# A change to a kernel

A Trainium2 kernel in raw Bass for eight cores. Each change is traced through the code before it is run; then its result is given, and at the end why.

## The inputs

From the reference program:

~~~python
kernel_name = 'mk_xattn_ffn_d1_seqx_r2_7c7620'
~~~

The reference program's inputs, by name, type and shape, before any split over the cores:

~~~text
x: float32 [4, 2048, 512]
ctx_1024: float32 [4, 77, 512]
fside_Bx16xSxS2_0: float32 [4, 16, 2048, 77]
L0_xattn_wq_w: float32 [512, 512]
L0_xattn_wk_w: float32 [512, 512]
L0_xattn_wv_w: float32 [512, 512]
L0_xattn_proj_w: float32 [512, 512]
L0_xattn_proj_b: float32 [512]
L0_ffn_w_fc: float32 [2048, 512]
L0_ffn_b_fc: float32 [2048]
L0_ffn_w_proj: float32 [512, 2048]
L0_ffn_b_proj: float32 [512]
~~~

## The kernel

This version passes the check below. Parts that the changes do not touch are left out, as marked.

~~~python
from contextlib import ExitStack
import numpy as np
import concourse.bass as bass
from concourse import mybir
ALU = mybir.AluOpType
ACT = mybir.ActivationFunctionType
AX_X = mybir.AxisListType.X
F32 = mybir.dt.float32
F32R = mybir.dt.float32r
BF16 = mybir.dt.bfloat16
I32 = mybir.dt.int32
CORES = 8
P = 128
HEADS = 16
EPS = 1e-5
BLOCK = 32
M_BITS = 3
EXPONENT = 0x7F800000
TINY = 2.0 ** -126
MAGIC = 1.5 * 2.0 ** (23 - M_BITS)
def at_least(eng, sem, value):
    if value > 0:
        eng.wait_ge(sem, value)
def xattn_ffn(nc, x, ctx_t, bias, wq, wk, wv, wp, proj_b, w_fc, b_fc, w_proj, b_proj, out, b_scratch):
    S, D = x.shape
    KEYS = ctx_t.shape[1]
    F = w_fc.shape[0]
    DC, FC = D // P, F // P
    HD = D // HEADS
    HG = P // HD
    G = HEADS // HG
    GK = HG * KEYS
    HH = HEADS // 2
    SC = HEADS * KEYS
    HK = HH * KEYS
    NPT = -(-HK // P)
    PR = -(-HK // NPT)
    STARTS = [min(c * PR, HK - PR) for c in range(NPT)]
    PIECES = [[c for c in range(NPT) if (STARTS[c] + PR > GK) == bool(part)] for part in range(2)]
    VD = HD + 1
    GV = HG * VD
    FIRST_HEAD = [STARTS[c] // KEYS for c in range(NPT)]
    HEADS_IN = [(STARTS[c] + PR - 1) // KEYS - FIRST_HEAD[c] + 1 for c in range(NPT)]
    HV = max(HEADS_IN)
    TILES = S // P
    QT = 4
    NB, XB = F // BLOCK, D // BLOCK
    B_FC, B_PROJ, B_OUT, BS = 0, F // D, F // D + 1, F // D + 2
    BR = BS * D // P
    WCH = F // D
    WCHUNKS = 2 * (F // (WCH * P))
    assert TILES == 2 * QT and G == 4 and WCH == 4 and HG * HD == P and WCHUNKS == 8
    stack = ExitStack()
    with stack:
        def sb(name, shape, dt):
            return stack.enter_context(nc.sbuf_tensor(name, shape, dt))
        def sem(name):
            return stack.enter_context(nc.semaphore(name))
        def by_block(ap, n):
            return ap.rearrange("p (n k) -> p n k", n=n)
        def spread(ap, n, k):
            return ap.unsqueeze(2).to_broadcast([P, n, k])
# ... lines 63 to 100 left out
        hq = sb("hq", [P, 2, F], BF16)
# ... lines 102 to 112 left out
        hmag = sb("hmag", [P, 2, NB], F32)
# ... lines 114 to 121 left out
        hq_t = prob[:].rearrange("p a b -> p (a b)")[:, 0:F].bitcast(BF16).rearrange("p (s c n) -> p s c n", s=2, c=FC)
# ... lines 123 to 126 left out
        psum = stack.enter_context(nc.psum_tensor("psum", [P, 8 * 512], F32))
        banks = psum[:].rearrange("p (b n) -> p b n", b=8)
        bank = [banks[:, b, :] for b in range(8)]
        TP_BANKS, AV_BANK, TO_BANK, PJ_BANK = (5, 4), 6, 4, 5
        K_BANK, V_BANK = 4, 6
# ... lines 132 to 151 left out
        s_done, biased, max_ready, exp_ready = sem("s_done"), sem("biased"), sem("max_ready"), sem("exp_ready")
        t2_done, prob_t_ready, av_done = sem("t2_done"), sem("prob_t_ready"), sem("av_done")
        rz_ready, o_ready, to_done = sem("rz_ready"), sem("o_ready"), sem("to_done")
        o_hi_ready, o_lo_ready, pj_done = sem("o_hi_ready"), sem("o_lo_ready"), sem("pj_done")
        x2_ready = sem("x2_ready")
        wchunk_loaded = [sem(f"wchunk_loaded{i}") for i in range(2)]
        wchunk_amax, wchunk_exp, wchunk_mag = sem("wchunk_amax"), sem("wchunk_exp"), sem("wchunk_mag")
        wchunk_sum, wchunk_q, wchunk_t, wchunk_out = sem("wchunk_sum"), sem("wchunk_q"), sem("wchunk_t"), sem("wchunk_out")
        ln2_stats, ln2_moments, ln2_ve, ln2_rstd = sem("ln2_stats"), sem("ln2_moments"), sem("ln2_ve"), sem("ln2_rstd")
        ln2_scales = sem("ln2_scales")
        xn2_ready, x_amax, x_exp, x_mag = sem("xn2_ready"), sem("x_amax"), sem("x_exp"), sem("x_mag")
        x_sum, xq_ready, t3_done, xq_t_ready = sem("x_sum"), sem("xq_ready"), sem("t3_done"), sem("xq_t_ready")
        u_done, gelu_ready, h_sum_pool = sem("u_done"), sem("gelu_ready"), sem("h_sum_pool")
        h_amax, h_exp, h_mag, h_sum = sem("h_amax"), sem("h_exp"), sem("h_mag"), sem("h_sum")
        hq_ready, t4_done, hq_t_ready = sem("hq_ready"), sem("t4_done"), sem("hq_t_ready")
        d_done, y_ready, y_stored = sem("d_done"), sem("y_ready"), sem("y_stored")
        Q_AT = {1: (0, 1), 2: (2, 3)}
        W_AT = {t: (t,) for t in range(TILES)}
        WQ_AT = {1: (2,), 2: (3, 4), 3: (5,), 4: (6,), 5: (7,)}
        NORM_AT = {4: (0,), 5: (1,)}
        PREP_AT = {6: (0, 1), 7: (2,)}
        WARM_UP = 48
        DVE_PARTS = [(0, 1)] * (TILES - 1) + [(0, 1, 2, 3)]
        POOL_PARTS = [(2, 3)] * (TILES - 1) + [()]
        def parts_before(parts, t, k):
            return sum(len(p) for p in parts[:t]) + parts[t].index(k)
        def chunks_before(step):
            return sum(len(c) for s, c in W_AT.items() if s < step)
        runs = []
        for c in range(NPT):
            i = STARTS[c] if c == 0 else STARTS[c - 1] + PR
            while i < STARTS[c] + PR:
                h, k = divmod(i, KEYS)
# ... lines 185 to 189 left out
        def _(sp):
            def load_x(t):
                sp.dma_start(x_all[:, t, :], x[t * P:(t + 1) * P, :]).then_inc(x_loaded[t], 16)
            def load_weight(dst, src, loaded):
                sp.dma_start(dst, src.rearrange("(r p) d -> p r d", p=P)).then_inc(loaded, 16)
            def load_b(src, first, n):
                rows = slice(first * (D // P), (first + n) * (D // P))
                sp.dma_start(b_raw[rows], src.rearrange("(r n) -> r n", n=P)).then_inc(b_loaded, 16)
            def place_b():
                sp.wait_ge(b_lo_ready, 1)
                sp.dma_start(b_scratch.rearrange("t (r n) -> r t n", n=P), b_terms).then_inc(b_stored, 16)
                sp.wait_ge(b_stored, 16)
                sp.wait_ge(zeroed, 8)
                sp.dma_start(b_rows[0:3 * BS, :], b_scratch.rearrange("t (s n) -> (t s) n", n=D)).then_inc(b_rows_ready, 16)
            def load_bias(t):
                at_least(sp, biased, 2 * (t - 1))
                sp.dma_start(bias_in[:, t % 2, :], bias[t * P:(t + 1) * P, :]).then_inc(bias_loaded[t % 2], 16)
            def load_chunk(c):
                at_least(sp, wchunk_q, c - 1)
                if c < WCHUNKS // 2:
                    src = w_fc[c * WCH * P:(c + 1) * WCH * P, :].rearrange("(r p) d -> p r d", p=P)
                    dst = hid[:, c % 2, :].rearrange("p (r d) -> p r d", r=WCH)
                else:
                    r = c - WCHUNKS // 2
                    src, dst = w_proj[r * P:(r + 1) * P, :], hid[:, c % 2, :]
                sp.dma_start(dst, src).then_inc(wchunk_loaded[c % 2], 16)
            def place_values():
                sp.wait_ge(v_rows_ready, 1)
                sp.wait_ge(zeroed, 7)
                for c, r, k, n, h, slot in runs[0::2]:
                    sp.dma_start(vals[r:r + n, c, slot], v_rows[k:k + n, h]).then_inc(vals_placed, 16)
            for t in range(QT):
                load_x(t)
            load_weight(ctx_sb[:], ctx_t, ctx_loaded)
            load_b(b_fc, B_FC, F // D)
            load_b(proj_b, B_PROJ, 1)
            load_b(b_proj, B_OUT, 1)
            load_weight(wk_raw, wk, wk_loaded)
            for i in range(2):
                part = slice(i * (D // 2), (i + 1) * (D // 2))
                load_weight(wq_raw[:, :, part], wq[:, part], wq_loaded[i])
            for t in range(QT, TILES):
                load_x(t)
            load_weight(wv_raw, wv, wv_loaded)
            load_bias(0)
            load_chunk(0)
            load_bias(1)
            load_chunk(1)
            load_weight(wp_raw, wp, wp_loaded)
            place_values()
            place_b()
            for t in range(2, TILES):
                load_bias(t)
                load_chunk(t)
            for t in range(TILES):
                sp.wait_ge(y_ready, t + 1)
                sp.dma_start(out[t * P:(t + 1) * P, :], x_all[:, t, :]).then_inc(y_stored, 16)
            sp.wait_ge(y_stored, 16 * TILES)
        @block.gpsimd
        def _(pool):
            nc.gpsimd.memset(eps[:], EPS).then_inc(zeroed, 1)
            nc.gpsimd.memset(neg_half[:], -0.5).then_inc(zeroed, 1)
            nc.gpsimd.memset(neg_one[:], -1.0).then_inc(zeroed, 1)
            nc.gpsimd.memset(ident[:], 0.0).then_inc(ident_zero, 1)
            nc.gpsimd.memset(ident_bf[:], 0.0).then_inc(ident_zero, 1)
            pool.wait_ge(ident_zero, 2)
            for m in (ident, ident_bf):
                nc.gpsimd.affine_select(out=m[:], in_=m[:], compare_op=ALU.not_equal, fill=1.0, base=0,
                                        pattern=[[-1, P]], channel_multiplier=1).then_inc(ident_ready, 1)
            def rstd1(pair):
                tiles = slice(pair * 2, (pair + 1) * 2)
                pool.wait_ge(ln1_moments, (pair + 1) * 2)
                nc.gpsimd.tensor_tensor(ve1[:, tiles], mv1[:, tiles, 1], eps[:], ALU.add).then_inc(ln1_ve, 1)
                pool.wait_ge(ln1_ve, pair + 1)
                nc.gpsimd.tensor_tensor(rs1[:, tiles], ve1[:, tiles], neg_half[:], ALU.pow).then_inc(ln1_rstd, 1)
            def place_values():
                pool.wait_ge(v_rows_ready, 1)
                for c, r, k, n, h, slot in runs[1::2]:
                    nc.gpsimd.dma_start(vals[r:r + n, c, slot], v_rows[k:k + n, h]).then_inc(vals_placed_pool, 16)
            def quantize_weights(c):
                w, magic = by_block(hid[:, c % 2, :], NB), spread(hmag[:, c % 2, :], NB, BLOCK)
                pool.wait_ge(wchunk_mag, c + 1)
                nc.gpsimd.tensor_tensor(w, w, magic, ALU.add).then_inc(wchunk_sum, 1)
                at_least(pool, wchunk_t, 2 * (c - 1))
                pool.wait_ge(wchunk_sum, c + 1)
                nc.gpsimd.tensor_tensor(by_block(hq[:, c % 2, :], NB), w, magic, ALU.subtract).then_inc(wchunk_q, 1)
            def place_pick():
                nc.gpsimd.memset(pick[:], 0.0).then_inc(pick_steps, 1)
                for term in range(3):
                    pool.wait_ge(pick_steps, term + 1)
                    nc.gpsimd.affine_select(out=pick[:], in_=pick[:], compare_op=ALU.not_equal, fill=1.0,
                                            base=-BS * term, pattern=[[-1, BS], [0, P]],
                                            channel_multiplier=1).then_inc(pick_steps, 1)
            def split_b():
                pool.wait_ge(b_loaded, 3 * 16)
                nc.gpsimd.tensor_copy(b_terms[:, 0, :], b_raw).then_inc(b_hi_ready, 1)
                pool.wait_ge(b_hi_ready, 1)
                nc.gpsimd.tensor_tensor(b_rest, b_raw, b_terms[:, 0, :], ALU.subtract).then_inc(b_rest_ready, 1)
                pool.wait_ge(b_rest_ready, 1)
                nc.gpsimd.tensor_copy(b_terms[:, 1, :], b_rest).then_inc(b_mid_ready, 1)
                pool.wait_ge(b_mid_ready, 1)
                nc.gpsimd.tensor_tensor(b_terms[:, 2, :], b_rest, b_terms[:, 1, :], ALU.subtract).then_inc(b_lo_ready, 1)
            def rstd2(t):
                col = slice(t, t + 1)
                pool.wait_ge(ln2_moments, t + 1)
                nc.gpsimd.tensor_tensor(ve2[:, col], mv2[:, t, 1:2], eps[:, 0:1], ALU.add).then_inc(ln2_ve, 1)
                nc.gpsimd.tensor_tensor(nm2[:, col], mv2[:, t, 0:1], neg_one[:], ALU.mult)
                pool.wait_ge(ln2_ve, t + 1)
                nc.gpsimd.tensor_tensor(rs2[:, col], ve2[:, col], neg_half[:, 0:1], ALU.pow).then_inc(ln2_rstd, 1)
                pool.wait_ge(ln2_rstd, t + 1)
                nc.gpsimd.tensor_tensor(nmr2[:, col], nm2[:, col], rs2[:, col], ALU.mult).then_inc(ln2_scales, 1)
            def quantize_x(t):
                pool.wait_ge(x_sum, t + 1)
                at_least(pool, t3_done, t - 1)
                nc.gpsimd.tensor_tensor(by_block(xq[:, t % 2, :], XB), by_block(xn2[:, t % 2, :], XB),
                                        spread(xmag[:, t % 2, :], XB, BLOCK), ALU.subtract).then_inc(xq_ready, 1)
# ... lines 306 to 317 left out
            quantize_weights(0)
            pool.wait_ge(wp_hi_ready, 1)
            nc.gpsimd.tensor_tensor(wp_lo[:], wp_raw, wp_hi[:].bitcast(F32), ALU.subtract).then_inc(wp_lo_ready, 1)
            quantize_weights(1)
            for t in range(TILES):
                for s in PREP_AT.get(t, ()):
                    quantize_x(s)
                for c in WQ_AT.get(t, ()):
                    quantize_weights(c)
                if t >= 2:
                    rstd2(t - 2)
            def hidden_sums(t):
                pool.wait_ge(h_mag, t + 1)
                for k in POOL_PARTS[t]:
                    rows = by_block(hid_slot[t % 3][:, k * D:(k + 1) * D], XB)
                    nc.gpsimd.tensor_tensor(rows, rows, spread(hmag[:, t % 2, k * XB:(k + 1) * XB], XB, BLOCK),
                                            ALU.add).then_inc(h_sum_pool, 1)
            def quantize_hidden(t):
                at_least(pool, t4_done, 2 * (t - 1))
                for k in range(4):
                    if k in DVE_PARTS[t]:
                        pool.wait_ge(h_sum, parts_before(DVE_PARTS, t, k) + 1)
                    else:
                        pool.wait_ge(h_sum_pool, parts_before(POOL_PARTS, t, k) + 1)
                    part = slice(k * D, (k + 1) * D)
                    nc.gpsimd.tensor_tensor(by_block(hq[:, t % 2, part], XB), by_block(hid_slot[t % 3][:, part], XB),
                                            spread(hmag[:, t % 2, k * XB:(k + 1) * XB], XB, BLOCK),
                                            ALU.subtract).then_inc(hq_ready, 1)
            for t in range(1, TILES + 1):
                hidden_sums(t - 1)
                quantize_hidden(t - 1)
# ... lines 349 to 354 left out
        def _(act):
            def evacuate_xn(t):
                act.wait_ge(t1_done, t + 1)
                at_least(act, q_done, t // QT * G)
                cols = slice(t % QT * P, (t % QT + 1) * P)
                nc.scalar.copy(xn_hi[:, :, cols], bank[T1_BANKS[t]].rearrange("p (c n) -> p c n", c=DC)
                               ).then_inc(xn_hi_ready, 1)
            def evacuate_q(half, g, b):
                act.wait_ge(q_done, half * G + g + 1)
                nc.scalar.copy(q_hi[:, half, g, :], bank[b]).then_inc(q_hi_ready, 1)
            def exponentials(t, first, groups):
                for g in range(first, first + groups):
                    act.wait_ge(max_ready, 2 * t + g // 2 + 1)
                    for h in range(g * HG, (g + 1) * HG):
                        part = prob[:, t % 2, h * KEYS:(h + 1) * KEYS]
                        last = nc.scalar.activation(part, part, ACT.Exp, bias=nmx[:, t % 2, h:h + 1])
                    last.then_inc(exp_ready, 1)
            def evacuate_probs(t, g):
                if g == 0:
                    at_least(act, av_done, 2 * t)
                act.wait_ge(t2_done, G * t + g + 1)
                pieces = PIECES[g % 2]
                nc.scalar.copy(prob_t[0:PR, g // 2, pieces[0]:pieces[-1] + 1, :].rearrange("p c n -> p (c n)"),
                               bank[TP_BANKS[g % 2]][0:PR, 0:len(pieces) * P]).then_inc(prob_t_ready, 1)
            def evacuate_o(t):
                act.wait_ge(to_done, t + 1)
                at_least(act, pj_done, t)
                nc.scalar.copy(o_hi[:].rearrange("p a b -> p (a b)"), bank[TO_BANK]).then_inc(o_hi_ready, 1)
            def evacuate_weights(c):
                for hf in range(2):
                    act.wait_ge(wchunk_t, 2 * c + hf + 1)
                    src = bank[2 + hf].bitcast(BF16)
                    if c < WCHUNKS // 2:
                        act.wait_ge(v_done, 1)
                        dst = wfc_t[:].rearrange("p k (c r m) -> p c r k m", r=WCH, m=P)[:, c, 2 * hf:2 * hf + 2]
                        src = src.rearrange("p (r k m) -> p r k m", r=2, k=DC)
                    else:
                        act.wait_ge(wp_lo_ready, 1)
                        r = c - WCHUNKS // 2
                        dst = wpj_t[:, hf * (FC // 2):(hf + 1) * (FC // 2), r * P:(r + 1) * P]
                        src = src.rearrange("p (k m) -> p k m", m=P)
                    nc.scalar.copy(dst, src).then_inc(wchunk_out, 1)
            def normalize2(t):
                act.wait_ge(ln2_scales, t + 1)
                at_least(act, xq_ready, t - 1)
                nc.scalar.activation(xn2[:, t % 2, :], x_all[:, t, :], ACT.Identity, bias=nmr2[:, t:t + 1],
                                     scale=rs2[:, t:t + 1]).then_inc(xn2_ready, 1)
            def evacuate_xq(t):
                act.wait_ge(t3_done, t + 1)
                at_least(act, u_done, 4 * (t - 1))
                nc.scalar.copy(xq_t[:, t % 2].rearrange("p a b -> p (a b)"),
                               bank[T3_BANKS[t]].bitcast(BF16)[:, 0:D]).then_inc(xq_t_ready, 1)
            def gelu(t, k):
                part = hid_slot[t % 3][:, k * D:(k + 1) * D]
                act.wait_ge(u_done, 4 * t + k + 1)
                at_least(act, hq_ready, 4 * (t - 2))
                nc.scalar.activation(part, bank[k], ACT.Gelu).then_inc(gelu_ready, 1)
            def evacuate_hq(t, hf):
                act.wait_ge(t4_done, 2 * t + hf + 1)
                at_least(act, d_done, t - 1)
                nc.scalar.copy(hq_t[:, t % 2, hf * (FC // 2):(hf + 1) * (FC // 2), :].rearrange("p a b -> p (a b)"),
                               bank[T4_BANK + hf].bitcast(BF16)).then_inc(hq_t_ready, 1)
            def upper_wq(i):
                part = slice(i * (D // 2), (i + 1) * (D // 2))
                act.wait_ge(wq_loaded[i], 16)
                nc.scalar.copy(wq_hi[:, :, part], wq_raw[:, :, part]).then_inc(wq_hi_ready, 1)
            for t in range(QT):
                evacuate_xn(t)
            upper_wq(0)
            act.wait_ge(k_done, 1)
            act.wait_ge(zeroed, 4)
            for h in range(HG):
                rows = slice(h * HD, (h + 1) * HD)
# ... lines 428 to 432 left out
            evacuate_q(0, 1, 1)
            act.wait_ge(zeroed, 6)
            act.wait_ge(v_done, 1)
            nc.scalar.copy(v_rows[0:KEYS, :, :, 0:HD], bank[V_BANK][0:KEYS, :].rearrange("k (f h d) -> k h f d", f=2, h=HH)
                           ).then_inc(v_rows_ready, 1)
# ... lines 438 to 441 left out
            for t in range(QT, TILES):
                evacuate_xn(t)
            act.wait_ge(wp_loaded, 16)
            nc.scalar.copy(wp_hi[:], wp_raw).then_inc(wp_hi_ready, 1)
            for t in range(TILES):
# ... lines 447 to 449 left out
                if t == 0:
                    exponentials(t, 2, 2)
                elif t == 1:
                    exponentials(t, 3, 1)
                elif last:
                    gelu(0, 0)
                    gelu(0, 1)
                evacuate_probs(t, 2)
                if last:
                    gelu(0, 2)
                evacuate_probs(t, 3)
                if last:
                    gelu(0, 3)
                if more:
                    exponentials(t + 1, 0, 2)
                for g in Q_AT.get(t, ()):
                    evacuate_q(1, g, g % 2)
                if last:
                    evacuate_xq(1)
                for c in W_AT.get(t, ()):
                    evacuate_weights(c)
                if t == 0:
                    evacuate_o(t)
                if more:
                    exponentials(t + 1, 2, 1)
                for s in NORM_AT.get(t, ()):
                    normalize2(s)
                if t == TILES - 2:
                    evacuate_xq(0)
                if t >= 1:
                    evacuate_o(t)
                if 1 <= t < TILES - 1:
                    exponentials(t + 1, 3, 1)
                if t == TILES - 2:
                    normalize2(2)
            for t in range(1, TILES + 2):
                if t + 2 < TILES:
                    normalize2(t + 2)
                for hf in range(2):
                    if t == 2 and hf == 0:
                        evacuate_hq(0, 0)
                        evacuate_hq(0, 1)
                    elif 2 < t < TILES or t >= TILES and hf == 1:
                        evacuate_hq(t - 2, hf)
                    if t < TILES:
                        gelu(t, 2 * hf)
                        gelu(t, 2 * hf + 1)
                    if t + 1 < TILES and hf == 0:
                        evacuate_xq(t + 1)
                    if t in (TILES - 1, TILES) and hf == 1:
                        evacuate_hq(t - 1, 0)
        @block.vector
        def _(dve):
            def moments1(pair):
                tiles = (2 * pair, 2 * pair + 1)
                for t in tiles:
                    dve.wait_ge(x_loaded[t], 16)
                    nc.vector.bn_stats(st1[:, t, :], x_all[:, t, :]).then_inc(ln1_stats, 1)
                for t in tiles:
                    dve.wait_ge(ln1_stats, t + 1)
                    nc.vector.bn_aggr(mv1[:, t, :], st1[:, t, :]).then_inc(ln1_moments, 1)
            def normalize1(t):
                dve.wait_ge(ln1_rstd, t // 2 + 1)
                at_least(dve, t1_done, t - QT + 1)
                nc.vector.tensor_scalar(xn[:, t % QT, :], x_all[:, t, :], mv1[:, t, 0:1], rs1[:, t:t + 1],
                                        ALU.subtract, ALU.mult).then_inc(xn_ready, 1)
            def lower_xn(t):
                cols = slice(t % QT * P, (t % QT + 1) * P)
                dve.wait_ge(xn_hi_ready, t + 1)
                nc.vector.tensor_tensor(xn_lo[:, :, cols], bank[T1_BANKS[t]].rearrange("p (c n) -> p c n", c=DC),
                                        xn_hi[:, :, cols].bitcast(F32), ALU.subtract).then_inc(xn_lo_ready, 1)
            def lower_wq(i):
                part = slice(i * (D // 2), (i + 1) * (D // 2))
                dve.wait_ge(wq_hi_ready, i + 1)
                nc.vector.tensor_tensor(wq_lo[:, :, part], wq_raw[:, :, part], wq_hi[:, :, part].bitcast(F32),
                                        ALU.subtract).then_inc(wq_lo_ready, 1)
            def lower_q(half, g, b):
                dve.wait_ge(q_hi_ready, half * G + g + 1)
                nc.vector.tensor_tensor(q_lo[half][:, g], bank[b].rearrange("p (t n) -> p t n", n=P),
                                        q_hi[:, half, g, :].bitcast(F32).rearrange("p (t n) -> p t n", n=P),
                                        ALU.subtract).then_inc(q_lo_ready, 1)
            def bias_added(t, hf):
                cols = slice(hf * HH * KEYS, (hf + 1) * HH * KEYS)
                dve.wait_ge(bias_loaded[t % 2], 16 * (t // 2 + 1))
                dve.wait_ge(s_done, 2 * t + hf + 1)
                at_least(dve, t2_done, G * (t - 1))
                nc.vector.tensor_tensor(prob[:, t % 2, cols].rearrange("p (g n) -> p g n", g=2),
                                        banks[:, 2 * hf:2 * hf + 2, 0:GK],
                                        bias_in[:, t % 2, cols].rearrange("p (g n) -> p g n", g=2),
                                        ALU.add).then_inc(biased, 1)
            def maxima(t, hf):
                cols = slice(hf * HH * KEYS, (hf + 1) * HH * KEYS)
                dve.wait_ge(biased, 2 * t + hf + 1)
                nc.vector.tensor_reduce(nmx[:, t % 2, hf * HH:(hf + 1) * HH],
                                        prob[:, t % 2, cols].rearrange("p (h k) -> p h k", h=HH),
                                        AX_X, ALU.max, negate=True).then_inc(max_ready, 1)
            def normalize_o(t):
                dve.wait_ge(av_done, 2 * t + 2)
                sums = rz[:].rearrange("p (b h) -> p b h", b=2)
                nc.vector.reciprocal(sums, av[:, :, :, HD]).then_inc(rz_ready, 1)
                dve.wait_ge(rz_ready, t + 1)
                at_least(dve, to_done, t)
                if t == 0:
                    dve.wait_ge(b_stored, 16)
                nc.vector.tensor_tensor(o_rows[:].rearrange("p (b h d) -> p b h d", b=2, h=HH), av[:, :, :, 0:HD],
                                        sums.unsqueeze(3).to_broadcast([P, 2, HH, HD]), ALU.mult).then_inc(o_ready, 1)
            def lower_o(t):
                dve.wait_ge(o_hi_ready, t + 1)
                nc.vector.tensor_tensor(o_lo[:].rearrange("p a b -> p (a b)"), bank[TO_BANK],
                                        o_hi[:].rearrange("p a b -> p (a b)").bitcast(F32),
                                        ALU.subtract).then_inc(o_lo_ready, 1)
            def residual(t):
                dve.wait_ge(pj_done, t + 1)
                nc.vector.tensor_tensor(x_all[:, t, :], bank[PJ_BANK], x_all[:, t, :], ALU.add).then_inc(x2_ready, 1)
            def weight_maxima(c, hf):
                half = slice(hf * (F // 2), (hf + 1) * (F // 2))
                dve.wait_ge(wchunk_loaded[c % 2], 16 * (c // 2 + 1))
                nc.vector.tensor_reduce(ham[:, hf * (NB // 2):(hf + 1) * (NB // 2)], by_block(hid[:, c % 2, half], NB // 2),
                                        AX_X, ALU.max, apply_absolute_value=True).then_inc(wchunk_amax, 1)
            def scale_weights(c):
                dve.wait_ge(wchunk_amax, 2 * c + 2)
                nc.vector.tensor_scalar(hexp, ham[:].bitcast(I32), EXPONENT, None,
                                        ALU.bitwise_and).then_inc(wchunk_exp, 1)
                dve.wait_ge(wchunk_exp, c + 1)
                at_least(dve, wchunk_q, c - 1)
                nc.vector.tensor_scalar(hmag[:, c % 2, :], ham[:], TINY, MAGIC,
                                        ALU.max, ALU.mult).then_inc(wchunk_mag, 1)
            def stats2(t):
                dve.wait_ge(x2_ready, t + 1)
                nc.vector.bn_stats(st2[:, t, :], x_all[:, t, :]).then_inc(ln2_stats, 1)
            def moments2(t):
                dve.wait_ge(ln2_stats, t + 1)
                nc.vector.bn_aggr(mv2[:, t, :], st2[:, t, :]).then_inc(ln2_moments, 1)
            def maxima_x(t):
                dve.wait_ge(xn2_ready, t + 1)
                nc.vector.tensor_reduce(xam[:, t % 2, :], by_block(xn2[:, t % 2, :], XB), AX_X, ALU.max,
                                        apply_absolute_value=True).then_inc(x_amax, 1)
            def exponents_x(t):
                dve.wait_ge(x_amax, t + 1)
                nc.vector.tensor_scalar(xex[:, t % 2, :], xam[:, t % 2, :].bitcast(I32), EXPONENT, None,
                                        ALU.bitwise_and).then_inc(x_exp, 1)
            def constants_x(t):
                dve.wait_ge(x_exp, t + 1)
                nc.vector.tensor_scalar(xmag[:, t % 2, :], xex[:, t % 2, :].bitcast(F32), TINY, MAGIC, ALU.max,
                                        ALU.mult).then_inc(x_mag, 1)
            def sums_x(t):
                dve.wait_ge(x_mag, t + 1)
                rows = by_block(xn2[:, t % 2, :], XB)
                nc.vector.tensor_tensor(rows, rows, spread(xmag[:, t % 2, :], XB, BLOCK), ALU.add).then_inc(x_sum, 1)
            def maxima_h(t, hf):
                half = slice(hf * (F // 2), (hf + 1) * (F // 2))
                dve.wait_ge(gelu_ready, 4 * t + 2 * hf + 2)
                nc.vector.tensor_reduce(ham[:, hf * (NB // 2):(hf + 1) * (NB // 2)],
                                        by_block(hid_slot[t % 3][:, half], NB // 2), AX_X, ALU.max,
                                        apply_absolute_value=True).then_inc(h_amax, 1)
            def exponents_h(t):
                dve.wait_ge(h_amax, 2 * t + 2)
                nc.vector.tensor_scalar(hexp, ham[:].bitcast(I32), EXPONENT, None,
                                        ALU.bitwise_and).then_inc(h_exp, 1)
            def constants_h(t):
                dve.wait_ge(h_exp, t + 1)
                nc.vector.tensor_scalar(hmag[:, t % 2, :], ham[:], TINY, MAGIC, ALU.max,
                                        ALU.mult).then_inc(h_mag, 1)
            def sums_h(t, k):
                dve.wait_ge(h_mag, t + 1)
                rows = by_block(hid_slot[t % 3][:, k * D:(k + 1) * D], XB)
                nc.vector.tensor_tensor(rows, rows, spread(hmag[:, t % 2, k * XB:(k + 1) * XB], XB, BLOCK),
                                        ALU.add).then_inc(h_sum, 1)
            def result(t):
                dve.wait_ge(d_done, t + 1)
                nc.vector.tensor_tensor(x_all[:, t, :], bank[D_BANKS[t % 2]], x_all[:, t, :], ALU.add).then_inc(y_ready, 1)
            for pair in range(QT // 2):
                moments1(pair)
            for t in range(QT):
# ... lines 624 to 655 left out
            for t in range(TILES):
# ... lines 657 to 680 left out
                for c in early:
                    weight_maxima(c, 0)
                    weight_maxima(c, 1)
                    scale_weights(c)
                if late and not early:
                    weight_maxima(late, 0)
                if t >= 1:
# ... lines 688 to 698 left out
                    exponents_h(0)
                    constants_h(0)
                    for k in DVE_PARTS[0]:
                        sums_h(0, k)
                if t >= 1:
                    residual(t - 1)
                lower_o(t)
                for step in (maxima_x, exponents_x, constants_x, sums_x):
                    for s in tiles[1:]:
                        step(s)
            stats2(TILES - 2)
            moments2(TILES - 2)
            for t in range(1, TILES + 3):
                prep = t + 2 < TILES
                quantized = 1 <= t - 1 < TILES
                if quantized:
                    maxima_h(t - 1, 0)
                    maxima_h(t - 1, 1)
                if prep:
                    maxima_x(t + 2)
                if quantized:
                    exponents_h(t - 1)
                if prep:
                    exponents_x(t + 2)
                if quantized:
                    constants_h(t - 1)
                if prep:
                    constants_x(t + 2)
                if quantized:
                    sums_h(t - 1, DVE_PARTS[t - 1][0])
                if t == 1:
                    residual(TILES - 1)
                if 3 <= t < TILES:
                    result(t - 3)
                if t == 1:
                    stats2(TILES - 1)
                if quantized:
                    for k in DVE_PARTS[t - 1][1:]:
                        sums_h(t - 1, k)
                if t == 1:
                    moments2(TILES - 1)
                if prep:
                    sums_x(t + 2)
                if t >= TILES:
                    result(t - 3)
        @block.tensor
        def _(pe):
            def transpose_xn(t):
                pe.wait_ge(xn_ready, t + 1)
                for c in range(DC):
                    last = nc.tensor.transpose(bank[T1_BANKS[t]][:, c * P:(c + 1) * P], xn[:, t % QT, c * P:(c + 1) * P], ident[:])
                last.then_inc(t1_done, 1)
            def queries(half, g, b):
                pe.wait_ge(xn_hi_ready, (half + 1) * QT)
                if half == 0:
                    pe.wait_ge(xn_lo_ready, g + 1)
                out_rows = slice(g * P, (g + 1) * P)
# ... lines 756 to 765 left out
            def scores(t, hf):
                half, i = t // QT, t % QT
                rows = slice(i * P, (i + 1) * P)
                at_least(pe, biased, 2 * (t - 1) + hf + 1)
                if hf == 1:
                    at_least(pe, wchunk_out, 2 * chunks_before(t - 1))
                pe.wait_ge(q_lo_ready, 2 * G if half else 2 * hf + 2 if t == 0 else G if t < 3 else G + 2)
                for g in (2 * hf, 2 * hf + 1):
                    dst = bank[g][:, 0:GK]
# ... lines 775 to 778 left out
            def transpose_probs(t, g):
                pe.wait_ge(exp_ready, G * t + g + 1)
                if g == 0:
                    at_least(pe, x2_ready, t - 1)
                elif g == 1:
                    at_least(pe, o_lo_ready, t)
                else:
                    pe.wait_ge(prob_t_ready, G * t + g - 1)
                for i, c in enumerate(PIECES[g % 2]):
                    first = g // 2 * HK + STARTS[c]
                    last = nc.tensor.transpose(bank[TP_BANKS[g % 2]][0:PR, i * P:(i + 1) * P],
                                               prob[:, t % 2, first:first + PR], ident[:])
                last.then_inc(t2_done, 1)
            def products(t, g):
                if g == 0:
                    at_least(pe, o_ready, t)
                pe.wait_ge(prob_t_ready, G * t + g + 1)
                for c in PIECES[g % 2]:
                    heads = slice(FIRST_HEAD[c] * VD, (FIRST_HEAD[c] + HEADS_IN[c]) * VD)
                    last = nc.tensor.matmul(bank[AV_BANK + g // 2][:, heads], prob_t[0:PR, g // 2, c, :],
                                            vals[0:PR, c, 0:HEADS_IN[c], g // 2, :],
                                            start=c == 0, stop=c == NPT - 1, skip_group_check=True)
                if g % 2:
                    last.then_inc(av_done, 1)
            def transpose_o(t):
                pe.wait_ge(o_ready, t + 1)
                for g in range(G):
                    last = nc.tensor.transpose(bank[TO_BANK][:, g * P:(g + 1) * P], o_rows[:, g * P:(g + 1) * P], ident[:])
                last.then_inc(to_done, 1)
            def project_upper(t):
                pe.wait_ge(o_hi_ready, t + 1)
                at_least(pe, x2_ready, t)
                nc.tensor.matmul(bank[PJ_BANK], pick[:, B_PROJ, :], b_rows[:], start=True, stop=False)
                for g in range(G):
                    nc.tensor.matmul(bank[PJ_BANK], o_hi[:, g, :], wp_hi[:, g, :], start=False, stop=False)
                    nc.tensor.matmul(bank[PJ_BANK], o_hi[:, g, :], wp_lo[:, g, :], start=False, stop=False)
            def project_lower(t):
                pe.wait_ge(o_lo_ready, t + 1)
                for g in range(G):
                    last = nc.tensor.matmul(bank[PJ_BANK], o_lo[:, g, :], wp_hi[:, g, :], start=False, stop=g == G - 1)
                last.then_inc(pj_done, 1)
            def transpose_weights(c):
                pe.wait_ge(wchunk_q, c + 1)
                for hf in range(2):
                    at_least(pe, wchunk_out, 2 * (c - 1) + hf + 1)
                    for i in range(FC // 2):
                        m = hf * (FC // 2) + i
                        last = nc.tensor.transpose(bank[2 + hf].bitcast(BF16)[:, i * P:(i + 1) * P],
                                                   hq[:, c % 2, m * P:(m + 1) * P], ident_bf[:])
                    last.then_inc(wchunk_t, 1)
            def transpose_xq(t):
                pe.wait_ge(xq_ready, t + 1)
                if t >= 2:
                    pe.wait_ge(xq_t_ready, t)
                    if T3_BANKS[t] == 0:
                        pe.wait_ge(gelu_ready, 4 * (t - 1) + 1)
                    else:
                        pe.wait_ge(x2_ready, TILES)
                for c in range(DC):
                    last = nc.tensor.transpose(bank[T3_BANKS[t]].bitcast(BF16)[:, c * P:(c + 1) * P],
                                               xq[:, t % 2, c * P:(c + 1) * P], ident_bf[:])
                last.then_inc(t3_done, 1)
            def hidden(t, k):
                at_least(pe, gelu_ready, 4 * (t - 1) + k + 1)
                nc.tensor.matmul(bank[k], pick[:, B_FC + k, :], b_rows[:], start=True, stop=False)
                for c in range(DC):
                    last = nc.tensor.matmul(bank[k], xq_t[:, t % 2, c, :], wfc_t[:, c, k * D:(k + 1) * D],
                                            start=False, stop=c == DC - 1)
                last.then_inc(u_done, 1)
            def transpose_hq(t, hf):
                pe.wait_ge(hq_ready, 4 * t + 2 * hf + 2)
                at_least(pe, hq_t_ready, 2 * (t - 1) + hf + 1)
                for i in range(FC // 2):
                    m = hf * (FC // 2) + i
                    last = nc.tensor.transpose(bank[T4_BANK + hf].bitcast(BF16)[:, i * P:(i + 1) * P],
                                               hq[:, t % 2, m * P:(m + 1) * P], ident_bf[:])
                last.then_inc(t4_done, 1)
            def second_product(t, hf):
                if hf == 0:
                    at_least(pe, y_ready, t - 1)
                    nc.tensor.matmul(bank[D_BANKS[t % 2]], pick[:, B_OUT, :], b_rows[:], start=True, stop=False)
                pe.wait_ge(hq_t_ready, 2 * t + hf + 1)
                for c in range(hf * (FC // 2), (hf + 1) * (FC // 2)):
                    last = nc.tensor.matmul(bank[D_BANKS[t % 2]], hq_t[:, t % 2, c, :], wpj_t[:, c, :],
                                            start=False, stop=c == FC - 1)
                if hf == 1:
                    last.then_inc(d_done, 1)
            pe.wait_ge(ident_ready, 2)
            for i in range(WARM_UP):
                nc.tensor.transpose(bank[V_BANK].bitcast(BF16)[:, 0:P], ident_bf[:], ident_bf[:])
            for t in range(QT):
                transpose_xn(t)
            pe.wait_ge(ctx_loaded, 16)
            pe.wait_ge(wk_loaded, 16)
# ... lines 873 to 902 left out
            for t in range(TILES):
# ... lines 904 to 911 left out
                elif t + 1 < TILES:
                    scores(t + 1, 1)
                    transpose_probs(t, 1)
                else:
                    pe.wait_ge(biased, 2 * TILES)
                    pe.wait_ge(wchunk_out, 2 * (WCHUNKS - 1))
                    pe.wait_ge(xq_t_ready, 1)
                    hidden(0, 0)
                    transpose_probs(t, 0)
                    hidden(0, 1)
                    transpose_probs(t, 1)
                    hidden(0, 2)
                    hidden(0, 3)
                products(t, 0)
                if t == 0:
# ... lines 927 to 933 left out
                if t + 1 < TILES:
                    pe.wait_ge(biased, 2 * (t + 2))
                else:
                    pe.wait_ge(gelu_ready, 4)
                    transpose_xq(1)
                for g in Q_AT.get(t, ()):
                    queries(1, g, g % 2)
                for c in W_AT.get(t, ()):
                    transpose_weights(c)
                if t >= 1:
                    pe.wait_ge(wp_lo_ready, 1)
                    pe.wait_ge(b_rows_ready, 16)
                    pe.wait_ge(pick_steps, 4)
                    project_upper(t - 1)
                    project_lower(t - 1)
                if t == TILES - 2:
                    transpose_xq(0)
                transpose_o(t)
            for t in range(1, TILES + 2):
                if t == 2:
                    transpose_hq(0, 0)
                    transpose_hq(0, 1)
                if t < TILES:
                    pe.wait_ge(xq_t_ready, t + 1)
                    hidden(t, 0)
                    hidden(t, 1)
                if 2 < t < TILES:
                    transpose_hq(t - 2, 0)
                if t < TILES:
                    if t == 1:
                        project_upper(TILES - 1)
                        project_lower(TILES - 1)
                        transpose_xq(t + 1)
                        pe.wait_ge(wchunk_out, 2 * WCHUNKS)
                    hidden(t, 2)
                    hidden(t, 3)
                if t > 2:
                    transpose_hq(t - 2, 1)
                if 1 < t < TILES - 1:
                    transpose_xq(t + 1)
                if t >= 2:
                    second_product(t - 2, 0)
                if t in (TILES - 1, TILES):
                    transpose_hq(t - 1, 0)
                if t >= 2:
                    second_product(t - 2, 1)
def build_program(shapes):
    nc = bass.Bass("TRN2", target_bir_lowering=False)
    args = [nc.dram_tensor(name, shape, F32, kind="ExternalInput").ap() for name, shape in shapes]
    out = nc.dram_tensor("out", shapes[0][1], F32, kind="ExternalOutput").ap()
    (terms,), (hidden_terms,) = shapes[7][1], shapes[9][1]
    b_scratch = nc.dram_tensor("b_scratch", (3, hidden_terms + 2 * terms), BF16, kind="Internal").ap()
    xattn_ffn(nc, *args, out, b_scratch)
    return nc
def kernel(x, ctx_1024, fside_Bx16xSxS2_0, L0_xattn_wq_w, L0_xattn_wk_w, L0_xattn_wv_w, L0_xattn_proj_w,
           L0_xattn_proj_b, L0_ffn_w_fc, L0_ffn_b_fc, L0_ffn_w_proj, L0_ffn_b_proj):
    from concourse.bass_utils import run_bass_kernel_spmd
    x, ctx, bias = np.asarray(x), np.asarray(ctx_1024), np.asarray(fside_Bx16xSxS2_0)
# ... lines 992 to 1000 left out
    for core in range(CORES):
# ... lines 1002 to 1009 left out
~~~

## The check

Each version is built for the chip and then run in the instruction-level simulator with its race detector on. The run must end, and the outputs must be finite and agree with the reference within bounds. A version can fail by a data race, a semaphore race, a deadlock, NaN or inf, wrong values, a read of memory that it has not written, or a refusal by the build. The simulator fills memory that was never written with NaN and refuses most reads of bytes that still belong to an earlier tile.

## Change 1, to the kernel above

~~~diff
--- before.py
+++ after.py
@@ -164,6 +164,7 @@
         u_done, gelu_ready, h_sum_pool = sem("u_done"), sem("gelu_ready"), sem("h_sum_pool")
         h_amax, h_exp, h_mag, h_sum = sem("h_amax"), sem("h_exp"), sem("h_mag"), sem("h_sum")
         hq_ready, t4_done, hq_t_ready = sem("hq_ready"), sem("t4_done"), sem("hq_t_ready")
+        hq_t_landed = [[sem(f"hq_t_landed{i}_{hf}") for hf in range(2)] for i in range(2)]
         d_done, y_ready, y_stored = sem("d_done"), sem("y_ready"), sem("y_stored")
         Q_AT = {1: (0, 1), 2: (2, 3)}
         W_AT = {t: (t,) for t in range(TILES)}
@@ -241,9 +242,23 @@
             for t in range(2, TILES):
                 load_bias(t)
                 load_chunk(t)
-            for t in range(TILES):
+            def transpose_hidden(t):
+                at_least(sp, d_done, t - 1)
+                for hf in range(2):
+                    sp.wait_ge(hq_ready, 4 * t + 2 * hf + 2)
+                    sp.dma_start_transpose(hq_t[:, t % 2, hf * (FC // 2):(hf + 1) * (FC // 2), :],
+                                           hq[:, t % 2, hf * (F // 2):(hf + 1) * (F // 2)]
+                                           ).then_inc(hq_t_landed[t % 2][hf], 16)
+            def store(t):
                 sp.wait_ge(y_ready, t + 1)
                 sp.dma_start(out[t * P:(t + 1) * P, :], x_all[:, t, :]).then_inc(y_stored, 16)
+            sp.wait_ge(t2_done, G * TILES)
+            for t in range(TILES - 1):
+                transpose_hidden(t)
+                if t >= 3:
+                    store(t - 3)
+            for t in range(TILES - 4, TILES):
+                store(t)
             sp.wait_ge(y_stored, 16 * TILES)
         @block.gpsimd
         def _(pool):
@@ -333,7 +348,9 @@
                     nc.gpsimd.tensor_tensor(rows, rows, spread(hmag[:, t % 2, k * XB:(k + 1) * XB], XB, BLOCK),
                                             ALU.add).then_inc(h_sum_pool, 1)
             def quantize_hidden(t):
-                at_least(pool, t4_done, 2 * (t - 1))
+                if t >= 2:
+                    for hf in range(2):
+                        pool.wait_ge(hq_t_landed[t % 2][hf], 16 * (t // 2))
                 for k in range(4):
                     if k in DVE_PARTS[t]:
                         pool.wait_ge(h_sum, parts_before(DVE_PARTS, t, k) + 1)
@@ -410,7 +427,7 @@
                 at_least(act, hq_ready, 4 * (t - 2))
                 nc.scalar.activation(part, bank[k], ACT.Gelu).then_inc(gelu_ready, 1)
             def evacuate_hq(t, hf):
-                act.wait_ge(t4_done, 2 * t + hf + 1)
+                act.wait_ge(t4_done, hf + 1)
                 at_least(act, d_done, t - 1)
                 nc.scalar.copy(hq_t[:, t % 2, hf * (FC // 2):(hf + 1) * (FC // 2), :].rearrange("p a b -> p (a b)"),
                                bank[T4_BANK + hf].bitcast(BF16)).then_inc(hq_t_ready, 1)
@@ -482,22 +499,17 @@
                     exponentials(t + 1, 3, 1)
                 if t == TILES - 2:
                     normalize2(2)
-            for t in range(1, TILES + 2):
+            for t in range(1, TILES):
                 if t + 2 < TILES:
                     normalize2(t + 2)
-                for hf in range(2):
-                    if t == 2 and hf == 0:
-                        evacuate_hq(0, 0)
-                        evacuate_hq(0, 1)
-                    elif 2 < t < TILES or t >= TILES and hf == 1:
-                        evacuate_hq(t - 2, hf)
-                    if t < TILES:
-                        gelu(t, 2 * hf)
-                        gelu(t, 2 * hf + 1)
-                    if t + 1 < TILES and hf == 0:
-                        evacuate_xq(t + 1)
-                    if t in (TILES - 1, TILES) and hf == 1:
-                        evacuate_hq(t - 1, 0)
+                gelu(t, 0)
+                gelu(t, 1)
+                if t + 1 < TILES:
+                    evacuate_xq(t + 1)
+                gelu(t, 2)
+                gelu(t, 3)
+            for hf in range(2):
+                evacuate_hq(TILES - 1, hf)
         @block.vector
         def _(dve):
             def moments1(pair):
@@ -608,6 +620,7 @@
                                         ALU.bitwise_and).then_inc(h_exp, 1)
             def constants_h(t):
                 dve.wait_ge(h_exp, t + 1)
+                at_least(dve, hq_ready, 4 * (t - 1))
                 nc.vector.tensor_scalar(hmag[:, t % 2, :], ham[:], TINY, MAGIC, ALU.max,
                                         ALU.mult).then_inc(h_mag, 1)
             def sums_h(t, k):
@@ -708,7 +721,7 @@
                         step(s)
             stats2(TILES - 2)
             moments2(TILES - 2)
-            for t in range(1, TILES + 3):
+            for t in range(1, TILES + 4):
                 prep = t + 2 < TILES
                 quantized = 1 <= t - 1 < TILES
                 if quantized:
@@ -728,8 +741,8 @@
                     sums_h(t - 1, DVE_PARTS[t - 1][0])
                 if t == 1:
                     residual(TILES - 1)
-                if 3 <= t < TILES:
-                    result(t - 3)
+                if 4 <= t <= TILES:
+                    result(t - 4)
                 if t == 1:
                     stats2(TILES - 1)
                 if quantized:
@@ -739,8 +752,8 @@
                     moments2(TILES - 1)
                 if prep:
                     sums_x(t + 2)
-                if t >= TILES:
-                    result(t - 3)
+                if t > TILES:
+                    result(t - 4)
         @block.tensor
         def _(pe):
             def transpose_xn(t):
@@ -847,7 +860,6 @@
                 last.then_inc(u_done, 1)
             def transpose_hq(t, hf):
                 pe.wait_ge(hq_ready, 4 * t + 2 * hf + 2)
-                at_least(pe, hq_t_ready, 2 * (t - 1) + hf + 1)
                 for i in range(FC // 2):
                     m = hf * (FC // 2) + i
                     last = nc.tensor.transpose(bank[T4_BANK + hf].bitcast(BF16)[:, i * P:(i + 1) * P],
@@ -857,7 +869,10 @@
                 if hf == 0:
                     at_least(pe, y_ready, t - 1)
                     nc.tensor.matmul(bank[D_BANKS[t % 2]], pick[:, B_OUT, :], b_rows[:], start=True, stop=False)
-                pe.wait_ge(hq_t_ready, 2 * t + hf + 1)
+                if t < TILES - 1:
+                    pe.wait_ge(hq_t_landed[t % 2][hf], 16 * (t // 2 + 1))
+                else:
+                    pe.wait_ge(hq_t_ready, hf + 1)
                 for c in range(hf * (FC // 2), (hf + 1) * (FC // 2)):
                     last = nc.tensor.matmul(bank[D_BANKS[t % 2]], hq_t[:, t % 2, c, :], wpj_t[:, c, :],
                                             start=False, stop=c == FC - 1)
@@ -949,34 +964,29 @@
                 if t == TILES - 2:
                     transpose_xq(0)
                 transpose_o(t)
-            for t in range(1, TILES + 2):
-                if t == 2:
-                    transpose_hq(0, 0)
-                    transpose_hq(0, 1)
-                if t < TILES:
-                    pe.wait_ge(xq_t_ready, t + 1)
-                    hidden(t, 0)
-                    hidden(t, 1)
-                if 2 < t < TILES:
-                    transpose_hq(t - 2, 0)
-                if t < TILES:
-                    if t == 1:
-                        project_upper(TILES - 1)
-                        project_lower(TILES - 1)
-                        transpose_xq(t + 1)
-                        pe.wait_ge(wchunk_out, 2 * WCHUNKS)
-                    hidden(t, 2)
-                    hidden(t, 3)
-                if t > 2:
-                    transpose_hq(t - 2, 1)
+            for t in range(1, TILES):
+                pe.wait_ge(xq_t_ready, t + 1)
+                hidden(t, 0)
+                hidden(t, 1)
+                if t == 1:
+                    project_upper(TILES - 1)
+                    project_lower(TILES - 1)
+                    transpose_xq(t + 1)
+                    pe.wait_ge(wchunk_out, 2 * WCHUNKS)
+                hidden(t, 2)
+                hidden(t, 3)
                 if 1 < t < TILES - 1:
                     transpose_xq(t + 1)
-                if t >= 2:
-                    second_product(t - 2, 0)
-                if t in (TILES - 1, TILES):
-                    transpose_hq(t - 1, 0)
-                if t >= 2:
-                    second_product(t - 2, 1)
+                if t >= 3:
+                    second_product(t - 3, 0)
+                    second_product(t - 3, 1)
+            for t in range(TILES - 3, TILES - 1):
+                second_product(t, 0)
+                second_product(t, 1)
+            for hf in range(2):
+                transpose_hq(TILES - 1, hf)
+            for hf in range(2):
+                second_product(TILES - 1, hf)
 def build_program(shapes):
     nc = bass.Bass("TRN2", target_bir_lowering=False)
     args = [nc.dram_tensor(name, shape, F32, kind="ExternalInput").ap() for name, shape in shapes]
~~~

### Trace

**Step 1. The hunks in order.**
- Four semaphores `hq_t_landed[slot][hf]` are added.
- SP gains `transpose_hidden(t)` for t = 0..6: a DMA transpose of `hq[:, t % 2, half]` into `hq_t[:, t % 2, half]`. A wait on `t2_done` stands before it, and the stores are interleaved.
- Pool `quantize_hidden` waits on `hq_t_landed` instead of `t4_done`.
- ACT `evacuate_hq` waits `t4_done >= hf + 1`, and its loop shrinks to one evacuation, tile 7.
- DVE `constants_h` gains `at_least(dve, hq_ready, 4 * (t - 1))`. `result` moves one trip later, and the loop ends at t = 11.
- PE `transpose_hq` loses its `hq_t_ready` wait and `second_product` waits on the new semaphores. The loop runs products three tiles behind, with tile 7 at the end.

**Step 2. Is the DMA transpose legal?** The source is bf16 [128, 1024] in SBUF. The destination is `hq_t[:, t % 2, 0:8, :]`, that is [128, 8, 128] bf16, in SBUF. The Trainium skill's DMA page asks for HWDGE, an SBUF destination, a 2-byte dtype, a partition dim that is a multiple of 16 and 32-byte alignment. SP is HWDGE, bf16 is 2 bytes and 128 is a multiple of 16. Inside the view the offsets are 0, 2048, 4096 and 6144 bytes, all multiples of 32; the base of `prob` is in lines left out.

The consumer needs `hq_t[p, c, n] = hq[n, c*128 + p]`, as the PE transposes of blocks `m * P:(m + 1) * P` gave. A transpose with a blocked destination gives that layout if the blocks are consecutive 128-column groups. No printed line settles the builder's block order, so a residual doubt stays here.

**Step 3. Do two transposing streams meet?** The same page warns that transposes from different descriptor streams corrupt each other. Only `sp.dma_start_transpose` appears in the printed code, so there is one stream. The page also says that two DMAs on one queue are not ordered; the two halves write disjoint columns and use separate semaphores, so no order is needed between them.

**Step 4. Does the DMA overwrite live `prob` data?** `hq_t` is `prob`'s first F = 2048 floats. The last readers are the PE transposes of probabilities, four increments of `t2_done` per tile, 32 in all. `sp.wait_ge(t2_done, G * TILES)` waits for 32. Exponentials come before them through `exp_ready`, and `bias_added` and `maxima` come before through `max_ready`. The wait covers readers and writers alike, including the case where tile 0's `hq` is ready before the attention tail ends.

**Step 5. Is each `hq` slot reused safely?**
- t = 0, 1: no wait, as the old value 2 * (t - 1) was also at most 0. Slot 0 was last read by chunk 6; `hidden(0, 0)` follows `wchunk_out` 14, so chunk 6 is evacuated before tile 0's gelu. Slot 1 was last read by chunk 7; `hidden(1, 2)` follows `wchunk_out` 16, and tile 1's quantization needs all four gelu parts.
- t = 2: slot 0 waits 16 * 1, the transpose of tile 0, on both halves.
- t = 4: 32, tiles 0 and 2.
- t = 7: slot 1 waits 48, tiles 1, 3 and 5.

**Step 6. Can mixed increments satisfy a landed wait?** The page warns about two DMAs in flight on one semaphore. Tile t + 2's DMA on the same semaphore is issued after `d_done >= t + 1`, so `second_product(t)` is complete and had itself waited for 16 * (t // 2 + 1). Before that DMA, the tile t one has reached its full count. For t = 6 the PE waits 64 on slot 0: tiles 0, 2, 4, 6. The counts agree, and each threshold has one meaning.

**Step 7. Is `hq_t` reused safely?** `transpose_hidden(t)` waits `d_done >= t - 1`, which is tile t - 2 multiplied. For tile 7, ACT waits `d_done` 6, so tile 5 in slot 1 is consumed. `t4_done` now has only tile 7's two increments, so `hf + 1` is right; `hq_t_ready` likewise reaches 1 and 2, which `second_product(7, hf)` awaits. The two transposes go to different banks, `T4_BANK + hf`, with no earlier use in this loop, so the removed wait has nothing left to guard. The value of `T4_BANK` is in lines left out.

**Step 8. `hmag`.** `constants_h(t)` overwrites slot t % 2, read by Pool for tile t - 2 in both the sums and the subtraction. `hq_ready >= 4 * (t - 1)` covers tiles 0..t - 2. At t = 2 it is 4, and at t = 7 it is 24. DVE's own reads precede in its queue, and for t = 2 onwards their results are implied by Pool's waits on `h_sum`.

**Step 9. PSUM.** `second_product(t)` waits `y_ready >= t - 1`, so `result(t - 2)` has freed its bank. `second_product(0)` now comes after `hidden(3, 3)`, later than before; at that point PE has waited `xq_t_ready` 4, so any T3 bank of tile 2 is evacuated. `transpose_xq(3)` follows `hidden(2, 3)`; it keeps its own `gelu_ready` or `x2_ready` wait. No new bank neighbour appears in the printed lines.

**Step 10. Does the new ring of waits close?**
- First trips: `second_product(0)` at PE t = 3 needs the tile 0 DMA, which needs `hq_ready` 4 and `t2_done` 32. Both come earlier.
- SP: tiles 0, 1, 2, 3, store 0, tile 4, store 1, tile 5, store 2, tile 6, store 3. Tile 3 needs `d_done` 2, PE t = 4. Store 0 needs `result(0)`, DVE t = 4, which follows `constants_h(3)` needing `hq_ready` 8 only.
- Middle: Pool's quantization of tile 6 waits for the tile 4 DMA, hence `d_done` 3, PE t = 5, which needs `y_ready` 1, already given at DVE t = 4.
- Late: tile 7's quantization waits for the tile 5 DMA, behind store 1 (`result(1)`, DVE t = 5) and `d_done` 4 (PE t = 6). `constants_h(7)` needs `hq_ready` 24, tile 5 quantized, which needs the tile 3 DMA.
- ACT: `evacuate_xq(t + 1)` stands before `gelu(t, 2)`, while PE issues the transpose after `hidden(t, 3)`; those matmuls need only tile t - 1's gelu parts, so that order closes.

The remaining Pool lines of this loop (349 to 354) are left out; if `quantize_x(t + 2)` stands there, PE t = 6 needs tile 7's from Pool t = 5, whose landed wait is tile 2, needing `d_done` 1 from PE t = 3. That is earlier, so no cycle appears.

**Step 11. Are all results and stores issued?** `result(t - 4)` runs for t = 4..8 in one branch and t = 9..11 in the other: 0..7, once each. SP stores 0..3 in the loop and 4..7 after it, making `y_stored` 128. The PE products run 0..4 in the loop, 5 and 6 after, then 7.

**Step 12. Weighing.** No printed line yields a fault; the ring of waits closes and every reuse has a wait. The riskiest new access is the SP transpose into bytes of `prob`, closed by `sp.wait_ge(t2_done, G * TILES)`. What remains open is the builder's handling of the blocked transpose and the unprinted bank names. The forecast is that the version passes.

Verdict before the run: it passes the check (chance of passing: 77 in 100).

### Result

The version passed the check. It also gave the right result on a Trainium2 chip.

## Why change 1 passed

A near version failed with a data race:

~~~text
RaceCondition: Single-core race (core 0)
WRITE(hmag) without proper synchronization with prior op READ(hmag) which is Pool instruction #130, but this WRITE is only synchronized with Pool instructions through #125.
Prior Instruction I-407 :  PL TensorTensor out=[dt.bfloat16@hq_set+3072:[[4096, 128], [1, 512]]] in=[dt.float32@pairs_set+1024:[[2270, 128], [1, 512]], dt.float32@hmag_set+96:[[128, 128], [1, 16], [0, 32]]] op=AluOpType.subtract  update:S[hq_ready]++1
[cut]
~~~

From that version to this one:

~~~diff
--- before.py
+++ after.py
@@ -621,4 +621,5 @@
             def constants_h(t):
                 dve.wait_ge(h_exp, t + 1)
+                at_least(dve, hq_ready, 4 * (t - 1))
                 nc.vector.tensor_scalar(hmag[:, t % 2, :], ham[:], TINY, MAGIC, ALU.max,
                                         ALU.mult).then_inc(h_mag, 1)
~~~

The change breaks most easily at `hmag`, whose two slots are written by DVE in `constants_h` and read by Pool in `quantize_hidden`.

In the passing kernel `constants_h` had no wait on Pool's reads, only the one on `h_exp`. The order came through ACT: trip t ran `evacuate_hq(t - 2, hf)` (tile 0's pair at t = 2) before `gelu(t, 2)`. That waited on `t4_done`, raised by `transpose_hq(t - 2, 1)` after `hq_ready` 4 * (t - 1). `maxima_h(t, 1)` needs `gelu(t, 3)`, so DVE followed Pool's last read of tile t - 2. The change removes those evacuations for every tile but 7. The wait that remains in `gelu`, `at_least(act, hq_ready, 4 * (t - 2))`, reaches only tile t - 3. For t below 7 `evacuate_xq(t + 1)` before `gelu(t, 2)` may reach further, through Pool lines left out; at t = 7 it does not run.

The line `at_least(dve, hq_ready, 4 * (t - 1))` restores the order: 4 at t = 2, 24 at t = 7.

The near version lacks it. Its message names a Pool subtract, #130, reading `hmag_set+96` and writing `hq_set+3072`. With rows of 128 and 4096 elements, that is slot 1, part k = 2, in `quantize_hidden`. DVE is ordered only through #125. The writer is `constants_h` of a later odd tile: after `constants_h(1)` nothing else in DVE's printed loop writes `hmag`.

The rule comes from code and message: a rewritten slot needs an ordering with its last reader.

The trace in hindsight. The forecast was right. Step 8 decided it: `hq_ready >= 4 * (t - 1)` covers tiles 0..t - 2, and its values 4 and 24 recount correctly. It did not say that the removed ACT evacuations had carried this order.

Step 10 is false twice, without effect. "needing `hq_ready` 8 only": `constants_h(3)` also needs `h_exp` 4, and `maxima_h(3, 1)` before it needs `gelu_ready` 16. "PE issues the transpose after `hidden(t, 3)`": at t = 1 `transpose_xq(2)` stands before `hidden(1, 2)`.

The pass and the chip run settle step 2's doubt about block order and alignment. Steps 7, 9 and 10 rested partly on left-out bank names and Pool lines.

To carry over. When a change moves work off an engine and deletes its evacuations, list the buffers whose reuse was ordered only through those waits, and check each rewritten slot against its last reader.
